# A change to a kernel

A Trainium2 kernel in raw Bass. Each change is traced through the code before it is run; then its result is given, and at the end why.

## The inputs

The reference program's inputs, by name, type and shape:

~~~text
x: float32 [16, 128, 256]
ctx_1024: float32 [16, 128, 128]
fside_BxSx2_0: float32 [16, 128, 2]
L0_attn_Wi: float32 [256, 256]
L0_attn_Wf: float32 [256, 256]
L0_attn_Wg: float32 [256, 256]
L0_attn_Wo: float32 [256, 256]
L0_attn_g_norm_weight: float32 [256]
L0_xattn_Wq: float32 [256, 256]
L0_xattn_Wkv: float32 [128, 512]
L0_xattn_Wout: float32 [256, 256]
L0_xattn_bout: float32 [256]
L0_ffn_w_gate: float32 [1024, 256]
L0_ffn_w_up: float32 [1024, 256]
L0_ffn_w_down: float32 [256, 1024]
~~~

## The kernel

This version passes the check below. Parts that the changes do not touch are left out, as marked.

~~~python
from contextlib import ExitStack
import concourse.bass as bass
from concourse import mybir
ALU = mybir.AluOpType
ACT = mybir.ActivationFunctionType
AX = mybir.AxisListType
F32 = mybir.dt.float32
F16 = mybir.dt.float16
P = 128
EPS = 1e-5
QMAX = 127.0
ROUND = 1536.0
def wait(eng, sem, value):
    if isinstance(value, int) and value <= 0:
        return
    eng.wait_ge(sem, value)
class Pipeline:
    def __init__(self, n, stages, unroll, first):
        self.n, self.stages, self.unroll, self.first = n, stages, unroll, first
    def at(self, step, s, only=None, **more):
        step(s % self.unroll, *[s - k if 0 <= s - k < self.n and (only is None or k in only) else None
                                for k in range(self.stages)], **more)
    def loop(self, eng, step):
        with eng.Fori(self.first, self.n // self.unroll) as turn:
            for u in range(self.unroll):
                step(u, *[turn * self.unroll + (u - k) for k in range(self.stages)])
def mixer_layer(nc, ctx, res, x, weights, gnw, B, S, D):
    G = 2
    NG = B // G
    DC = D // P
    GP = G * DC
    X, QS, region_w, region_g, ident, ident16, ones, K, psum, psum16, WqS, boutS, wmean = res
    ROOT = D ** -0.5
    I_, F_, G_, O_ = range(4)
    def sb(name, shape, dt=F32):
        return ctx.enter_context(nc.sbuf_tensor(name, shape, dt))
    def sem(name):
        return ctx.enter_context(nc.semaphore(name))
    n_w = 4 * DC * D
    W = region_w[:, 0:n_w].rearrange("p (n c d) -> p n c d", n=4, c=DC)
    Wlow = region_w[:, n_w:n_w + n_w // 2].bitcast(F16).rearrange("p (n c d) -> p n c d", n=4, c=DC)
    Wter = sb("Wter", [P, 4, DC, D], F16)
    WT = sb("WT", [P, DC, 4, D], F16)
# ... lines 44 to 48 left out
    junk = sb("junk", [P, 3, G, D], F16)
# ... lines 50 to 52 left out
    U = sb("U", [P, G, D], F16); XT = sb("XT", [P, G, DC, P], F16)
# ... lines 54 to 60 left out
    UO = sb("UO", [P, G, D], F16); OT = sb("OT", [P, G, DC, P], F16)
    Y = X; X1 = X
# ... lines 63 to 90 left out
    def span(t):
        return slice(t * G, (t + 1) * G) if isinstance(t, int) else bass.ds(t * G, G)
    def one(t, b):
        return slice(t * G + b, t * G + b + 1) if isinstance(t, int) else bass.ds(t * G + b, 1)
# ... lines 95 to 98 left out
    def loads(sp):
        for n, w in enumerate(weights):
            sp.dma_start(W[:, n], w.rearrange("(c p) d -> p c d", p=P)).then_inc(w_in[n], 16)
        sp.dma_start(gn[:], gnw.rearrange("(c p) -> p c", p=P), allow_slow_non_contiguous=True).then_inc(gn_in, 16)
        for n in range(4):
            sp.dma_start(X[:, 4 * n:4 * n + 4, :],
# ... lines 105 to 151 left out
    def scalar(act):
# ... lines 153 to 157 left out
        def step(_, f, m, b, c, d, e):
# ... lines 159 to 175 left out
            if e is not None:
                act.wait_ge(q_done, e + 1)
                act.activation(flat(QS[:, span(e), :]), flat(ps_y), ACT.Copy).then_inc(Q_done, 1)
            if m is not None:
                act.activation(flat(GG[:, span(m), :]), flat(ps_g), ACT.Copy)
# ... lines 181 to 194 left out
            if d is not None:
                act.wait_ge(x1T_done, d + 1)
                wait(act, q_done, d)
                act.activation(X1T[:], ps_x1t, ACT.Copy).then_inc(X1T_done, 1)
        return step
    def vector(dve):
# ... lines 201 to 221 left out
        def step(_, f, m, b, c, d, e):
            if f is not None:
                wait(dve, xT_done, f)
                for k in range(G):
                    ins = dve.tensor_scalar(U[:, k], tile(X, f, k), xq[:, one(f, k)], ROUND, ALU.mult, ALU.add)
# ... lines 227 to 251 left out
            if b is not None:
                dve.wait_ge(oo_done, b + 1)
                dve.tensor_reduce(oabs[:, span(b)], GG[:, span(b), :], AX.X, ALU.max,
# ... lines 255 to 282 left out
            if c is not None:
                dve.wait_ge(y_done, c + 1)
                for k in range(G):
                    ins = dve.scalar_tensor_tensor(out=tile(Y, c, k), in0=ps_y[:, k], scalar=do[:, one(c, k)],
                                                   in1=tile(X, c, k), op0=ALU.mult, op1=ALU.add,
# ... lines 288 to 383 left out
    def group(n):
        return slice(4 * n, 4 * n + 4)
    def x_squares(act, n):
        act.wait_ge(x_in[n], 16)
        for b in range(4 * n, 4 * n + 4):
            ins = act.activation(GG[:, b, :], X[:, b, :], ACT.Square, scale=ROOT, accum_out=xsq[:, b:b + 1])
# ... lines 390 to 396 left out
    def x_scales(dve, n):
        g, s = group(n), 5 * n
        dve.wait_ge(x_in[n], 16)
        dve.tensor_reduce(xabs[:, g], X[:, g, :], AX.X, ALU.max, apply_absolute_value=True).then_inc(xscale_done, 1)
# ... lines 401 to 414 left out
    return dict(x_squares=x_squares, x_rms=x_rms, x_scales=x_scales, loads=loads, gpsimd=gpsimd, scalar=scalar, vector=vector, tensor=tensor,
                steps=Pipeline(NG, 6, 1, 5), NG=NG, Q_done=Q_done, x1_done=x1_done, uo_done=uo_done,
# ... lines 417 to 426 left out
def attention_tables(nc, ctx, res, ctx_in, pos, Wq, Wkv, Wout, bout, B, S, D, HD):
    WqS, WkvS, WoutS, boutS, qcos, qsin, kcos, ksin, exp_scale, region_t = res
    PD = pos.shape[2]
    NF = HD // PD // 2
    A = B * PD * NF
    CD = ctx_in.shape[2]
    def sb(name, shape, dt=F32):
        return ctx.enter_context(nc.sbuf_tensor(name, shape, dt))
    def sem(name):
        return ctx.enter_context(nc.semaphore(name))
    ctx_all = region_t[:].rearrange("p (b d) -> p b d", b=B)
    pos_all = sb("pos_all", [P, B * PD])
    big = sb("big", [P, 3]); bigall = sb("bigall", [P, 3])
    sg = sb("sg", [P, 8])
# ... lines 441 to 447 stand in the diff
    def load_positions(sp):
        sp.dma_start(pos_all[:].rearrange("p (b a) -> p b a", a=PD), pos.rearrange("b s a -> s b a")).then_inc(pos_in, 16)
    def loads(sp):
        sp.dma_start(WqS[:], Wq.rearrange("(c p) d -> p c d", p=P)).then_inc(attn_in, 16)
# ... lines 452 to 458 stand in the diff
    def angles(dve):
        dve.wait_ge(pos_in, 16)
        view = arg[:, 0].rearrange("p (k f) -> p k f", f=NF)
        for f in range(NF):
            dve.tensor_scalar(view[:, :, f], pos_all[:], float(ROPE_BASE ** (-f / NF)), None,
                              ALU.mult).then_inc(step_done, 1)
        dve.wait_ge(step_done, NF)
# ... lines 466 to 469 left out
        dve.tensor_scalar(turns_i[:], turns[:], -ROUND32, None, ALU.add).then_inc(step_done, 1)
        dve.wait_ge(step_done, NF + 3)
        dve.scalar_tensor_tensor(out=arg1[:], in0=turns_i[:], scalar=-TWO_PI_HI, in1=arg[:], op0=ALU.mult,
                                 op1=ALU.add).then_inc(step_done, 1)
        dve.wait_ge(step_done, NF + 4)
        dve.scalar_tensor_tensor(out=arg2[:], in0=turns_i[:], scalar=TWO_PI_HI - TWO_PI, in1=arg1[:], op0=ALU.mult,
                                 op1=ALU.add).then_inc(step_done, 1)
# ... lines 477 to 483 stand in the diff
        dve.wait_ge(bigall_done, 1)
        dve.tensor_scalar(sg[:, 0:1], bigall[:, 0:1], D / QK_TOP, 1e-30, ALU.mult, ALU.max)
        dve.scalar_tensor_tensor(out=sg[:, 1:2], in0=bigall[:, 1:2], scalar=CD / QK_TOP, in1=bigall[:, 2:3],
                                 op0=ALU.mult, op1=ALU.mult).then_inc(step_done, 1)
        dve.wait_ge(step_done, NF + 6)
        dve.tensor_scalar(sg[:, 2:3], sg[:, 1:2], 1e-30, None, ALU.max).then_inc(step_done, 1)
        dve.wait_ge(step_done, NF + 7)
        dve.scalar_tensor_tensor(out=exp_scale[:], in0=sg[:, 0:1], scalar=float(HD) ** -0.5, in1=sg[:, 2:3],
# ... lines 492 to 498 left out
        for f, cos, sin in ((3, qcos, qsin), (4, kcos, ksin)):
            dve.tensor_scalar(cos[:], sc[:, 1], sg[:, f:f + 1], None, ALU.mult)
            pairs = sin[:].rearrange("p (a e) -> p a e", e=2)
            dve.tensor_scalar(pairs[:, :, 0], sc[:, 0], sg[:, f + 2:f + 3], None, ALU.mult)
            ins = dve.tensor_scalar(pairs[:, :, 1], sc[:, 0], sg[:, f:f + 1], None, ALU.mult)
        ins.then_inc(tables_done, 1)
    def scalar(act):
# ... lines 506 to 512 stand in the diff
    R = P // 4
    NT = H // 4
    NCH = 4
    HC = H // NCH
    NA = HD // 2
    NB = 4
    def sb(name, shape, dt=F32):
        return ctx.enter_context(nc.sbuf_tensor(name, shape, dt))
    def sem(name):
        return ctx.enter_context(nc.semaphore(name))
    CS = [sb(f"CS{i}", [P, P]) for i in range(2)]
    CT = sb("CT", [P, P])
    KS = sb("KS", [P, D])
    V = [region_g[:, i * H * R:(i + 1) * H * R].rearrange("p (h r) -> p h r", r=R) for i in range(NB)]
# ... lines 527 to 549 stand in the diff
    AT_done = sem("AT_done"); aT_done = sem("aT_done"); ATT_done = sem("ATT_done"); y_done = sem("y2_done")
    Y_done = sem("Y2_done"); mean_done = sem("mean2_done"); var_done = sem("var2_done"); t1_done = sem("t12_done")
    rstd_done = sem("rstd2_done")
    ps_L = psum[:, 0:2, :].rearrange("p b (h k) -> p b h k", k=P)
    ps_P = psum[:, 2:4, :].rearrange("p b (h k) -> p b h k", k=P)
    ps_T = psum16[:, 4, :].rearrange("p (t k) -> p t k", k=P)
    ps_m = psum16[0:H, 4, 0:P]
    ps_kv = psum[:, 5, :]
    ps_c = psum[:, 5, 0:P]
    ps_v = psum[:, 6, :].rearrange("p (n q) -> p n q", q=P)
    ps_po = psum[:, 7, :]
    ps_heads = psum[:, 7, :].rearrange("p (h r) -> p h r", r=R // 2)
    ps_at = psum[:, 7, 0:D].rearrange("p (c q) -> p c q", q=P)
# ... lines 563 to 568 stand in the diff
                i = ph % 2
                wait(sp, cT_done, t0 - 1)
                sp.dma_start(CS[i][:], ctx_in[t0]).then_inc(c_in[i], 16)
            if t3 is not None:
                i = (ph - 3) % NB
                sp.wait_ge(MT_done, t3 + 1)
                for j in range(4):
                    sp.dma_start(QT[i][R * j + 3 * HD:R * j + 3 * HD + 1, :, :],
                                 MT[NT * j:NT * j + NT, :]).then_inc(shift_in, 16)
        return step
    def gpsimd(pool):
# ... lines 580 to 582 left out
        nc.gpsimd.memset(KA[:], 0.0).then_inc(filled, 1)
        pool.wait_ge(filled, 1)
        nc.gpsimd.memset(KA[:, :, 3 * HD:3 * HD + 1], SHIFT_ROW).then_inc(filled, 1)
# ... lines 586 to 594 left out
        def step(ph, t0, t1_, t2, t3, t4, t5):
            if t0 is not None:
                wait(pool, q2_done, t0)
                rotate(QS[:, t0, :], qcos, qsin, t0, rqA, rqB, RQ, rq_prod, rq_done)
# ... lines 599 to 607 left out
            if t0 is not None:
                pool.wait_ge(k1_done, t0 + 1)
                wait(pool, kT_done, t0)
                nc.gpsimd.tensor_tensor(KA[:, :, HD:2 * HD], RK[:].rearrange("p (h d) -> p h d", d=HD),
                                        KA[:, :, 0:HD], ALU.subtract).then_inc(k2_done, 1)
# ... lines 613 to 617 left out
            if t0 is not None:
                pool.wait_ge(q1_done, t0 + 1)
                wait(pool, qT_done, t0)
                nc.gpsimd.tensor_tensor(QA[:, :, 2 * HD:3 * HD], RQ[:].rearrange("p (h d) -> p h d", d=HD),
                                        QA[:, :, 0:HD], ALU.subtract).then_inc(q2_done, 1)
        return step
    def scalar(act):
        def step(ph, t0, t1_, t2, t3, t4, t5, after_exp=None):
            def exp(t, c):
                if t is None:
                    return
                act.wait_ge(LT_done, NCH * t + c + 1)
                wait(act, pv_done, NCH * t + c - 1)
                act.activation(PB[c % 2][:], ps_P, ACT.Exp, scale=exp_scale[:, 0:1]).then_inc(exp_done, 1)
            if t0 is not None:
                act.wait_ge(cT_done, t0 + 1)
                wait(act, kv_done, t0)
                act.activation(CT[:], ps_c, ACT.Copy).then_inc(CT_done, 1)
            exp(t4, 2)
# ... lines 637 to 645 stand in the diff
                wait(act, rk_prod, t0)
                act.activation(KS[:], ps_kv[:, 0:D], ACT.Copy).then_inc(K_done, 1)
            if t4 is not None:
                act.wait_ge(pv_done, NCH * t4 + NCH)
                wait(act, poT_done, t4)
                act.activation(PO[:], ps_v, ACT.Copy).then_inc(PO_done, 1)
            if after_exp is not None:
# ... lines 653 to 662 stand in the diff
                wait(act, var_done, t5)
                act.activation(junk[:], Y[:, t5, :], ACT.Square, bias=nmean_r[:, col(t5)], scale=D ** -0.5,
                               accum_out=yvar[:, col(t5)]).then_inc(var_done, 1)
            if t4 is not None:
                act.wait_ge(aT_done, t4 + 1)
                wait(act, y_done, t4)
                act.activation(ATT[:], ps_at, ACT.Copy).then_inc(ATT_done, 1)
            exp(t3, 1)
        return step
    def vector(dve):
        dve.wait_ge(filled, 2)
        def step(ph, t0, t1_, t2, t3, t4, t5):
            def rowmax(c):
                if t2 is None:
                    return
# ... lines 678 to 693 stand in the diff
                wait(dve, AT_done, t4)
                dve.reciprocal(rs[:], ps_heads[:, :, HD]).then_inc(rs_done, 1)
            if t4 is not None:
                dve.wait_ge(rs_done, t4 + 1)
                wait(dve, aT_done, t4)
                dve.tensor_tensor(AT[:], ps_heads[:, :, 0:HD], rs[:].unsqueeze(2).broadcast_to([P, H, HD]),
                                  ALU.mult).then_inc(AT_done, 1)
            if t1_ is not None:
                dve.wait_ge(qT_done, t1_ + 1)
                dve.tensor_copy(QT[(ph - 1) % NB][:], ps_T).then_inc(QT_done, 1)
            rowmax(3)
            if t0 is not None:
                dve.wait_ge(rk_done, t0 + 1)
                wait(dve, kT_done, t0)
                ka = KA[:].rearrange("p h (r d) -> p h r d", d=HD)
                dve.tensor_copy(ka[:, :, 0:3:2], RK[:].rearrange("p (h d) -> p h d", d=HD).unsqueeze(2)
                                .broadcast_to([P, H, 2, HD])).then_inc(k1_done, 1)
            if t2 is not None:
                dve.wait_ge(max_done, NCH * t2 + NCH)
                wait(dve, mT_done, t2)
                dve.tensor_scalar(MN[:], M[:], -1.0 / SHIFT_ROW, None, ALU.mult).then_inc(mn_done, 1)
            if t5 is not None:
                dve.wait_ge(rstd_done, t5 + 1)
                dve.tensor_scalar(X2[:, t5, :], Y[:, t5, :], nmean[:, col(t5)], rstd[:, col(t5)], ALU.add,
                                  ALU.mult).then_inc(X2_done, 1)
# ... lines 719 to 722 left out
            if t0 is not None:
                dve.wait_ge(rq_done, t0 + 1)
                wait(dve, qT_done, t0)
                dve.tensor_copy(QA[:, :, 0:2 * HD].rearrange("p h (r d) -> p h r d", r=2),
                                RQ[:].rearrange("p (h d) -> p h d", d=HD).unsqueeze(2).broadcast_to([P, H, 2, HD])).then_inc(q1_done, 1)
            if t2 is not None:
                dve.wait_ge(mT_done, t2 + 1)
                wait(dve, shift_in, 64 * t2)
                dve.tensor_copy(MT[:], ps_m).then_inc(MT_done, 1)
        return step
    def tensor(pe):
        def step(ph, t0, t1_, t2, t3, t4, t5, after_exp=None):
            def logits(c):
                if t2 is None:
                    return
# ... lines 738 to 749 stand in the diff
                    return
                i = (ph - lag) % NB
# ... lines 752 to 761 stand in the diff
                    return
                if c == 0:
                    pe.wait_ge(V_done, t + 1)
                    wait(pe, PO_done, t)
                pe.wait_ge(exp_done, NCH * t + c + 1)
                for e in range(2):
                    for g in range(4):
                        h = HC * c + 2 * g + e
                        ins = pe.matmul(ps_v[R * g:R * g + R, c], V[(ph - lag) % NB][:, h],
                                        PB[c % 2][:, g // 2, 2 * (g % 2) + e],
                                        start=(e == 0), stop=(e == 1), tile_position=(0, R * g))
                ins.then_inc(pv_done, 1)
            logits(0)
            if t0 is not None:
                pe.wait_ge(c_in[ph % 2], 16 * (t0 // 2 + 1) if isinstance(t0, int) else (t0 + 2 - ph % 2) * 8)
                wait(pe, V_done, t0)
                pe.transpose(ps_c, CS[ph % 2][:], ident[:]).then_inc(cT_done, 1)
            logitsT(t4, 4, 2)
            values(t4, 4, 1)
            if t1_ is not None:
                pe.wait_ge(k2_done, t1_ + 1)
                wait(pe, MT_done, t1_ - 1)
                ka = KA[:].rearrange("p h r -> p (h r)")
                for n in range(NT):
                    ins = pe.transpose(ps_T[:, n], ka[:, n * P:(n + 1) * P], ident16[:])
                ins.then_inc(kT_done, 1)
# ... lines 788 to 790 left out
            if t0 is not None:
                pe.wait_ge(CT_done, t0 + 1)
                pe.matmul(ps_kv, CT[:], WkvS[:], start=True, stop=True).then_inc(kv_done, 1)
            logits(2)
            values(t4, 4, 3)
            if after_exp is not None:
                after_exp()
# ... lines 798 to 805 stand in the diff
                ins.then_inc(qT_done, 1)
            if t4 is not None:
                pe.wait_ge(PO_done, t4 + 1)
                wait(pe, Y_done, t4)
                for n in range(NCH):
                    ins = pe.transpose(ps_po[:, n * P:(n + 1) * P], PO[:, n], ident[:])
                ins.then_inc(poT_done, 1)
# ... lines 813 to 821 left out
            if t4 is not None:
                pe.wait_ge(ATT_done, t4 + 1)
                for n in range(DC):
                    ins = pe.matmul(ps_y, ATT[:, n], WoutS[:, n], start=(n == 0), stop=(n == DC - 1))
                ins.then_inc(y_done, 1)
            if t2 is not None:
                pe.wait_ge(mn_done, t2 + 1)
                if t1_ is not None:
                    pe.wait_ge(QT_done, t1_ + 1)
                pe.transpose(ps_m, MN[:].rearrange("p j t -> p (j t)"), ident16[:]).then_inc(mT_done, 1)
        return step
    def fill_values(pool, i):
# ... lines 834 to 845 stand in the diff
    DC, IC = D // P, I // P
    n_w = 3
    size = IC * D
    NT = 2 * n_w
    def sb(name, shape, dt=F32):
        return ctx.enter_context(nc.sbuf_tensor(name, shape, dt))
    def sem(name):
        return ctx.enter_context(nc.semaphore(name))
    raw = region_k[:, 0:n_w * size].rearrange("p (n k) -> p n k", n=n_w)
    low = region_k[:, n_w * size:n_w * size + size // 2].bitcast(F16)
    ter = region_w[:, 0:n_w * size // 2].bitcast(F16).rearrange("p (n k) -> p n k", n=n_w)
    wabs = sb("fwabs", [P, n_w]); thr = sb("fthr", [P, n_w]); nthr = sb("fnthr", [P, n_w])
    w_in = [sem(f"fw_in{n}") for n in range(n_w)]
    abs_done = sem("abs_done"); tot_done = sem("tot_done"); mean_done = sem("fmean_done"); thr_done = sem("fthr_done")
    low_done = sem("low_done"); ter_done = sem("ter_done"); T_done = sem("T_done"); WT_done = sem("fWT_done")
    WT2_done = sem("fWT2_done")
    ps_t = [psum16[:, 2 + b % 2, :] for b in range(NT)]
    ps_tot = psum[:, 7, 0:n_w]
    def loads(sp):
        for n, w in enumerate((w_gate, w_up, w_down)):
            sp.dma_start(raw[:, n].rearrange("p (c d) -> p c d", c=w.shape[0] // P),
# ... lines 867 to 871 left out
    def total(pe):
        pe.wait_ge(abs_done, n_w)
        pe.matmul(ps_tot, ones[:], wabs[:], start=True, stop=True).then_inc(tot_done, 1)
        pe.wait_ge(mean_done, 1)
    def thresholds(dve):
        dve.wait_ge(tot_done, 1)
        dve.tensor_scalar(wmean[:, 4:4 + n_w], ps_tot, 1.0 / (D * I), EPS, ALU.mult, ALU.add).then_inc(mean_done, 1)
        dve.wait_ge(mean_done, 1)
        dve.tensor_scalar(thr[:], wmean[:, 4:4 + n_w], 0.5, None, ALU.mult)
        dve.tensor_scalar(nthr[:], wmean[:, 4:4 + n_w], -0.5, None, ALU.mult).then_inc(thr_done, 1)
        dve.wait_ge(thr_done, 1)
    def ternary(dve, n):
        wait(dve, ter_done, n)
        dve.tensor_scalar(low, raw[:, n], nthr[:, n:n + 1], None, ALU.is_lt).then_inc(low_done, 1)
        dve.wait_ge(low_done, n + 1)
        dve.scalar_tensor_tensor(out=ter[:, n], in0=raw[:, n], scalar=thr[:, n:n + 1], in1=low,
                                 op0=ALU.is_gt, op1=ALU.subtract).then_inc(ter_done, 1)
    def transposes(pe, n):
        pe.wait_ge(ter_done, n_w)
# ... lines 891 to 904 left out
    def second_bank(act, n):
        act.wait_ge(T_done, 2 * n + 2)
        act.activation(FW[:, 2 * n + 1], ps_t[1], ACT.Copy).then_inc(WT2_done, 1)
    return dict(loads=loads, magnitudes=magnitudes, total=total, thresholds=thresholds, ternary=ternary,
                transposes=transposes, first_bank=first_bank, second_bank=second_bank, n_w=n_w,
                ter_done=ter_done, WT_done=WT_done, WT2_done=WT2_done)
def ffn_layer(nc, ctx, res, out, B, S, D, I):
    X2, region_q, region_g, FW, ident16, K, wmean, psum, psum16 = res
    DC, IC = D // P, I // P
# ... lines 914 to 917 left out
    def sb(name, shape, dt=F32):
        return ctx.enter_context(nc.sbuf_tensor(name, shape, dt))
    def sem(name):
        return ctx.enter_context(nc.semaphore(name))
# ... lines 922 to 924 left out
    U = sb("FU", [P, D], F16); XT = sb("FXT", [P, DC, P], F16)
    SG = region_q[:, 0:I]
    HH = region_q[:, I:3 * I].rearrange("p (b i) -> p b i", b=2)
    UH = region_q[:, 3 * I:3 * I + I // 2].bitcast(F16)
    HT = region_g[:, I:2 * I].bitcast(F16).rearrange("p (b c q) -> p b c q", b=2, q=P)
# ... lines 930 to 934 left out
    junk = region_g[:, 0:D // 2].bitcast(F16)
# ... lines 936 to 948 left out
    def col(t):
        return slice(t, t + 1) if isinstance(t, int) else bass.ds(t, 1)
    def half(n):
        return slice(n * HI, n * HI + HI)
    def sync(sp):
        with sp.Fori(0, B) as t:
            sp.wait_ge(out_done, t + 1)
            sp.dma_start(out[t], OUT[:, t, :]).then_inc(stored, 16)
        sp.wait_ge(stored, 16 * B)
    def gpsimd(pool):
        def step(ph, t0_, t1_, t2, t3, t4, t5, t6):
            if t2 is not None:
                n = 4 * t2
                pool.wait_ge(habs_done, t2 + 1)
                nc.gpsimd.tensor_tensor(t0[:, 0:1], habs[:, col(t2)], us[:, col(t2)], ALU.mult).then_inc(chain, 1)
# ... lines 964 to 969 left out
                nc.gpsimd.tensor_tensor(hs[:, col(t2)], t0[:, 2:3], wmean[:, DOWN:DOWN + 1], ALU.mult)
                pool.wait_ge(chain, n + 4)
                nc.gpsimd.tensor_tensor(hq[:, col(t2)], t0[:, 3:4], us[:, col(t2)], ALU.mult).then_inc(hscale_done, 1)
# ... lines 973 to 983 left out
    def scalar(act):
        def step(ph, t0_, t1_, t2, t3, t4, t5, t6):
            if t1_ is not None:
                for n in range(2):
                    act.wait_ge(gate_done[n], t1_ + 1)
                    wait(act, hh_done[n], t1_)
                    act.activation(SG[:, half(n)], ps_gate[n], ACT.Silu,
# ... lines 991 to 996 left out
            if t3 is not None:
                act.wait_ge(hT_done, t3 + 1)
                wait(act, y_done, t3 - 1)
                act.activation(HT[:, (ph + 1) % 2], ps_hT, ACT.Copy, bias=-ROUND).then_inc(HT_done, 1)
            if t2 is not None:
                act.wait_ge(hscale_done, t2 + 1)
                wait(act, hT_done, t2)
                act.activation(UH[:], HH[:, ph], ACT.Copy, bias=ROUND, scale=hq[:, col(t2)]).then_inc(uh_done, 1)
        return step
    def vector(dve):
        def step(ph, t0_, t1_, t2, t3, t4, t5, t6):
# ... lines 1008 to 1014 left out
            if t1_ is not None:
                hh = HH[:, (ph + 1) % 2]
                for n in range(2):
# ... lines 1018 to 1020 left out
                    dve.tensor_tensor(hh[:, half(n)], SG[:, half(n)], ps_up[n], ALU.mult).then_inc(hh_done[n], 1)
# ... lines 1022 to 1026 left out
            if t1_ is not None:
                for n in range(2):
                    dve.wait_ge(hh_done[n], t1_ + 1)
                dve.tensor_reduce(habs[:, col(t1_)], hh, AX.X, ALU.max,
# ... lines 1031 to 1036 left out
    def tensor(pe):
        def step(ph, t0_, t1_, t2, t3, t4, t5, t6):
            if t1_ is not None:
                pe.wait_ge(XT_done, t1_ + 1)
                for n in range(2):
                    for psx, w, free, done in ((ps_gate, gateT, sg_done, gate_done), (ps_up, upT, hh_done, up_done)):
                        wait(pe, free[n], t1_)
                        for c in range(DC):
                            ins = pe.matmul(psx[n], XT[:, c], w[c][:, half(n)], start=(c == 0), stop=(c == DC - 1))
# ... lines 1046 to 1058 left out
            if t4 is not None:
                pe.wait_ge(HT_done, t4 + 1)
                wait(pe, Y_done, t4)
                for c in range(IC):
                    ins = pe.matmul(ps_y, HT[:, ph, c], downT[:, c], start=(c == 0), stop=(c == IC - 1))
                ins.then_inc(y_done, 1)
        return step
    def scales(dve, group, lo, hi):
        t = slice(lo, hi)
        dve.tensor_reduce(xabs[:, t], X2[:, t, :], AX.X, ALU.max, apply_absolute_value=True).then_inc(scales_done, 1)
# ... lines 1069 to 1076 left out
    return dict(sync=sync, gpsimd=gpsimd, scalar=scalar, vector=vector, tensor=tensor, scales=scales,
                steps=Pipeline(B, 7, 2, 3))
# ... lines 1079 to 1086 left out
def decoder_layer(nc, x, ctx_in, pos, Wi, Wf, Wg, Wo, gnw, Wq, Wkv, Wout, bout, w_gate, w_up, w_down, out):
    B, S, D = x.shape
    H = 32
    HD = D // H
    I = w_gate.shape[0]
    assert S == P and ctx_in.shape[2] == P
    with ExitStack() as ctx:
        def sb(name, shape, dt=F32):
            return ctx.enter_context(nc.sbuf_tensor(name, shape, dt))
        DC = D // P
        X = sb("X", [P, B, D])
        region_q = sb("region_q", [P, B * D])
        region_k = sb("region_k", [P, 3 * 2 * I + I])
# ... lines 1100 to 1102 left out
        QS = region_q[:].rearrange("p (b d) -> p b d", b=B)
        ident = sb("ident", [P, P]); ident16 = sb("ident16", [P, P], F16); ones = sb("ones", [P, P])
        K = Constants(sb, B)
        wmean = sb("wmean", [P, 8])
        WqS = sb("WqS", [P, DC, D]); WkvS = sb("WkvS", [P, 2 * D]); WoutS = sb("WoutS", [P, DC, D])
        boutS = sb("boutS", [P, D])
        qcos = sb("qcos", [P, B * HD // 2]); qsin = sb("qsin", [P, B * HD]); kcos = sb("kcos", [P, B * HD // 2])
        ksin = sb("ksin", [P, B * HD]); exp_scale = sb("exp_scale", [P, 1])
        FW = sb("FW", [P, 6, I], F16)
        psum = ctx.enter_context(nc.psum_tensor("psum", [P, 8, 512], F32))
        psum16 = psum[:].bitcast(F16)
        tables = attention_tables(nc, ctx, (WqS, WkvS, WoutS, boutS, qcos, qsin, kcos, ksin, exp_scale, region_t),
                                  ctx_in, pos, Wq, Wkv, Wout, bout, B, S, D, HD)
        mixer = mixer_layer(nc, ctx, (X, QS, region_w, region_g, ident, ident16, ones, K, psum, psum16, WqS, boutS,
                                      wmean), x, (Wi, Wf, Wg, Wo), gnw, B, S, D)
        attn = attention_layer(nc, ctx, (X, QS, region_k, region_g, region_t, ident, ident16, K, psum, psum16, WkvS,
                                         WoutS, qcos, qsin, kcos, ksin, exp_scale), ctx_in, B, S, D, H, HD)
        ffw = ffn_weights(nc, ctx, (FW, region_k, region_w, ident16, ones, wmean, psum, psum16), w_gate, w_up, w_down,
                          D, I)
        ffn = ffn_layer(nc, ctx, (X, region_q, region_g, FW, ident16, K, wmean, psum, psum16), out, B, S, D, I)
# ... lines 1123 to 1127 left out
        F_LOOP = ffn["steps"].first * ffn["steps"].unroll
        F_ALL = B + ffn["steps"].stages - 1
        LAST_EXP = A_ALL - BESIDE + 1
        NG, NCH = mixer["NG"], attn["NCH"]
        with nc.Block() as block:
            @block.sync
            def _(sp):
                tables["load_positions"](sp)
# ... lines 1136 to 1141 stand in the diff
                attn["steps"].loop(sp, step)
                for s in range(A_END, A_ALL):
                    attn["steps"].at(step, s)
                ffn["sync"](sp)
            @block.gpsimd
# ... lines 1147 to 1153 stand in the diff
                    if s == 0:
                        mixer["x_rms"](pool, 1)
                    if s == 1:
                        mixer["x_rms"](pool, 2)
                    if s == 2:
                        mixer["x_rms"](pool, 3)
# ... lines 1160 to 1166 stand in the diff
                    attn["fill_values"](pool, k)
                mixer["steps"].at(mix, M_END)
                for k in range(BESIDE):
                    mixer["steps"].at(mix, M_END + 1 + k)
                    if k < 2:
                        pool.wait_ge(mixer["uo_done"], 2 * (k + 2) + 2 if k == 0 else NG)
                        attn["fill_values"](pool, k + 2)
                    if k == 0:
# ... lines 1175 to 1182 stand in the diff
                attn["steps"].loop(pool, att)
                feed = ffn["gpsimd"](pool)
                for s in range(A_END, A_ALL):
                    attn["steps"].at(att, s)
                    if s >= A_ALL - BESIDE:
                        ffn["steps"].at(feed, s - (A_ALL - BESIDE))
                for s in range(BESIDE, F_LOOP):
                    ffn["steps"].at(feed, s)
# ... lines 1191 to 1194 left out
            def _(act):
                act.preload_act_table_set("silu_and_others")
                mix = mixer["scalar"](act)
                tables["scalar"](act)
                mixer["x_squares"](act, 0)
                for s in range(mixer["steps"].first):
# ... lines 1201 to 1207 left out
                    if s < 2:
                        ffw["magnitudes"](act, s)
                    if s == 1:
                        ffw["magnitudes"](act, 2)
                mixer["steps"].loop(act, mix)
                mixer["steps"].at(mix, M_END)
                act.preload_act_table_set("exp_and_others")
                att = attn["scalar"](act)
# ... lines 1216 to 1227 stand in the diff
                feed = ffn["scalar"](act)
                def silu_table():
                    act.preload_act_table_set("silu_and_others")
                for s in range(A_END, A_ALL):
                    attn["steps"].at(att, s, after_exp=silu_table if s == LAST_EXP else None)
                    if s == LAST_EXP:
                        act.wait_ge(attn["rq_done"], B)
                    if s >= A_ALL - BESIDE:
# ... lines 1236 to 1242 left out
            def _(dve):
                tables["angles"](dve)
                mix = mixer["vector"](dve)
                for s in range(mixer["steps"].first):
# ... lines 1247 to 1253 left out
                    if s == 1:
                        tables["factors"](dve)
                    if s == 2:
                        ffw["thresholds"](dve)
                    if s == 3:
                        ffw["ternary"](dve, 0)
                    if s == 4:
                        ffw["ternary"](dve, 1)
                        ffw["ternary"](dve, 2)
                mixer["steps"].loop(dve, mix)
                mixer["steps"].at(mix, M_END)
                att = attn["vector"](dve)
# ... lines 1266 to 1275 stand in the diff
                feed = ffn["vector"](dve)
                for s in range(A_END, A_ALL):
                    attn["steps"].at(att, s)
                    if s >= A_ALL - BESIDE:
                        dve.wait_ge(attn["rq_done"], B)
                        ffn["steps"].at(feed, s - (A_ALL - BESIDE))
                    if s == A_END + 1:
                        dve.wait_ge(attn["X2_done"], 1 * B // 4)
                        ffn["scales"](dve, 0, 0 * B // 4, 1 * B // 4)
                    if s == A_END + 2:
                        dve.wait_ge(attn["X2_done"], 3 * B // 4)
                        ffn["scales"](dve, 1, 1 * B // 4, 3 * B // 4)
                dve.wait_ge(attn["X2_done"], 4 * B // 4)
# ... lines 1289 to 1291 left out
                ffn["steps"].loop(dve, feed)
                for s in range(B, F_ALL):
                    ffn["steps"].at(feed, s)
            @block.tensor
            def _(pe):
                mix = mixer["tensor"](pe)
                for s in range(mixer["steps"].first):
                    mixer["steps"].at(mix, s)
# ... lines 1300 to 1306 stand in the diff
                banks = mixer["banks_read"]
                pe.wait_ge(banks["i"], NG)
                pe.wait_ge(banks["g"], NG)
                for k in range(BESIDE):
                    mixer["steps"].at(mix, M_END + 1 + k)
                    ffw["transposes"](pe, k)
                    if k == 0:
                        pe.wait_ge(banks["ni"], NG)
# ... lines 1315 to 1317 left out
                        pe.wait_ge(banks["xT"], NG)
                        pe.wait_ge(banks["oT"], NG)
                    attn["steps"].at(att, k)
                mixer["steps"].at(mix, M_END + 1 + BESIDE)
                pe.wait_ge(ffw["WT_done"], ffw["n_w"])
                pe.wait_ge(ffw["WT2_done"], ffw["n_w"])
                pe.wait_ge(banks["h"], NG)
                pe.wait_ge(banks["x1T"], NG)
                pe.wait_ge(banks["y"], NG)
                pe.wait_ge(banks["q"], NG)
                for s in range(BESIDE, A_LOOP):
                    attn["steps"].at(att, s)
                attn["steps"].loop(pe, att)
                feed = ffn["tensor"](pe)
                GATE_UP = 1
                def gate_up():
                    pe.wait_ge(attn["max_done"], NCH * B)
                    pe.wait_ge(attn["exp_done"], NCH * B)
                    ffn["steps"].at(feed, GATE_UP, only=(GATE_UP,))
                for s in range(A_END, A_ALL):
                    attn["steps"].at(att, s, after_exp=gate_up if s == LAST_EXP else None)
                    if s == A_ALL - BESIDE:
                        pe.wait_ge(attn["MT_done"], B)
                    if s == A_ALL - BESIDE + 2:
                        pe.wait_ge(attn["V_done"], B)
# ... lines 1343 to 1369 left out
~~~

## The check

Each version is built for the chip and then run in the instruction-level simulator with its race detector on. The run must end, and the outputs must be finite and agree with the reference within bounds. A version can fail by a data race, a semaphore race, a deadlock, NaN or inf, wrong values, a read of memory that it has not written, or a refusal by the build. The simulator fills memory that was never written with NaN and refuses most reads of bytes that still belong to an earlier tile.

## Change 1, to the kernel above

~~~diff
--- before.py
+++ after.py
@@ -441,7 +441,7 @@
     arg = sb("arg", [P, 2, A]); turns = sb("turns", [P, 2, A]); turns_i = sb("turns_i", [P, 2, A])
     arg1 = sb("arg1", [P, 2, A]); arg2 = sb("arg2", [P, 2, A]); arg3 = sb("arg3", [P, 2, A])
     sc = sb("sc", [P, 2, A])
-    attn_in = sem("attn_in"); pos_in = sem("pos_in")
+    attn_in = sem("attn_in"); out_in = sem("out_in"); pos_in = sem("pos_in")
     big_done = sem("big_done"); bigall_done = sem("bigall_done"); step_done = sem("step_done")
     arg_done = sem("arg_done"); sin_done = sem("sin_done")
     tables_done = sem("tables_done")
@@ -452,7 +452,11 @@
         sp.dma_start(boutS[:], bout.rearrange("(a d) -> a d", a=1).broadcast_to([P, D])).then_inc(attn_in, 16)
         sp.dma_start(WkvS[:], Wkv).then_inc(attn_in, 16)
         sp.dma_start(ctx_all[:], ctx_in.rearrange("b s d -> s b d")).then_inc(attn_in, 16)
-        sp.dma_start(WoutS[:], Wout.rearrange("(c p) d -> p c d", p=P)).then_inc(attn_in, 16)
+    def load_out(sp):
+        for k in range(4):
+            for i in range(4):
+                at, head = HD * (4 * k + i), HD * (4 * i + k)
+                sp.dma_start(WoutS[at:at + HD], Wout.rearrange("(c p) d -> p c d", p=P)[head:head + HD]).then_inc(out_in, 16)
     def gpsimd(pool):
         pool.wait_ge(big_done, 3)
         nc.gpsimd.partition_all_reduce(bigall[:], big[:], P, bass.bass_isa.ReduceOp.max).then_inc(bigall_done, 1)
@@ -477,7 +481,7 @@
         dve.wait_ge(step_done, NF + 5)
         dve.tensor_scalar(arg3[:], arg2[:], PI_BELOW, -PI_BELOW, ALU.min, ALU.max).then_inc(arg_done, 1)
     def factors(dve):
-        dve.wait_ge(attn_in, 5 * 16)
+        dve.wait_ge(attn_in, 4 * 16)
         dve.tensor_reduce(big[:, 0:1], WqS[:], AX.XY, ALU.max, apply_absolute_value=True).then_inc(big_done, 1)
         dve.tensor_reduce(big[:, 1:2], WkvS[:, 0:D], AX.X, ALU.max, apply_absolute_value=True).then_inc(big_done, 1)
         dve.tensor_reduce(big[:, 2:3], ctx_all[:], AX.XY, ALU.max, apply_absolute_value=True).then_inc(big_done, 1)
@@ -506,7 +510,7 @@
         act.wait_ge(arg_done, 1)
         act.activation(sc[:], arg3[:], ACT.Sin).then_inc(sin_done, 1)
     return dict(load_positions=load_positions, loads=loads, gpsimd=gpsimd, angles=angles, factors=factors,
-                scalar=scalar, tables_done=tables_done, attn_in=attn_in)
+                scalar=scalar, tables_done=tables_done, attn_in=attn_in, load_out=load_out, out_in=out_in)
 def attention_layer(nc, ctx, res, ctx_in, B, S, D, H, HD):
     X1, QS, region_k, region_g, region_t, ident, ident16, K, psum, psum16, WkvS, WoutS, qcos, qsin, kcos, ksin, exp_scale = res
     DC = D // P
@@ -527,23 +531,22 @@
     rqA = sb("rqA", [P, D]); rqB = sb("rqB", [P, D]); rkA = sb("rkA", [P, D]); rkB = sb("rkB", [P, D])
     RQ = sb("RQ", [P, D]); RK = sb("RK", [P, D])
     QA = sb("QA", [P, H, R], F16); KA = sb("KA", [P, H, R], F16)
-    nq, nk = NT * P // 2, NT * 4 * P // 2
+    nq = NT * P // 2
     QT = [region_t[:, i * nq:(i + 1) * nq].bitcast(F16).rearrange("p (n q) -> p n q", q=P) for i in range(NB)]
-    kt_space = [sb(f"kt{i}", [P, nk])[:] for i in range(NB - 1)] + [region_k[:, 0:nk]]
-    KT = [space.bitcast(F16).rearrange("p (n j q) -> p n j q", j=4, q=P) for space in kt_space]
+    KT = [sb(f"kt{i}", [P, NT, P], F16) for i in range(NB)]
     M = sb("M", [P, 4, NT]); MN = sb("MN", [P, 4, NT], F16); MT = sb("MT", [H, P], F16)
     PB = [sb(f"PB{i}", [P, 2, HC // 2, P]) for i in range(2)]
     PO = sb("PO", [P, NCH, P]); rs = sb("rs", [P, H]); AT = sb("AT", [P, H, HD]); ATT = sb("ATT", [P, DC, P])
     Y = X1; X2 = X1
     ysum = sb("y2sum", [P, B]); nmean = sb("n2mean", [P, B]); yvar = sb("y2var", [P, B])
     rstd = sb("r2std", [P, B]); nmean_r = sb("n2mean_r", [P, B]); t1 = sb("t12", [P, 1]); junk = sb("junk2", [P, D], F16)
-    filled = sem("filled"); V_filled = sem("V_filled"); KT_filled = sem("KT_filled"); X2_done = sem("X2_done")
+    filled = sem("filled"); V_filled = sem("V_filled"); X2_done = sem("X2_done")
     c_in = [sem(f"c_in{i}") for i in range(2)]
     cT_done = sem("cT_done"); CT_done = sem("CT_done"); kv_done = sem("kv_done"); K_done = sem("K_done"); V_done = sem("V_done")
     rq_prod = sem("rq_prod"); rq_done = sem("rq_done"); rk_prod = sem("rk_prod"); rk_done = sem("rk_done")
     q1_done = sem("q1_done"); k1_done = sem("k1_done"); q2_done = sem("q2_done"); k2_done = sem("k2_done")
     kT_done = sem("kT_done"); qT_done = sem("qT_done"); QT_done = sem("QT_done")
-    KT_low_done = sem("KT_low_done"); KT_high_done = sem("KT_high_done")
+    KT_done = sem("KT_done")
     L_done = sem("L_done"); max_done = sem("max_done"); mn_done = sem("mn_done"); mT_done = sem("mT_done")
     MT_done = sem("MT_done"); shift_in = sem("shift_in"); LT_done = sem("LT_done"); exp_done = sem("exp_done")
     pv_done = sem("pv_done"); PO_done = sem("PO_done"); poT_done = sem("poT_done"); rs_done = sem("rs_done")
@@ -563,6 +566,8 @@
     ps_y = psum[:, 7, 0:D]
     def col(t):
         return slice(t, t + 1) if isinstance(t, int) else bass.ds(t, 1)
+    def slots(c):
+        return 4 * (c // 2), 2 * (c % 2)
     def sync(sp):
         def step(ph, t0, t1_, t2, t3, t4, t5):
             if t0 is not None:
@@ -637,9 +642,7 @@
             if t1_ is not None:
                 act.wait_ge(kT_done, t1_ + 1)
                 wait(act, LT_done, NCH * (t1_ - 3))
-                for j in range(2, 4):
-                    ins = act.activation(KT[(ph - 1) % NB][R * j:R * j + R, :, j], ps_T[R * j:R * j + R], ACT.Copy)
-                ins.then_inc(KT_high_done, 1)
+                act.activation(KT[(ph - 1) % NB][:], ps_T, ACT.Copy).then_inc(KT_done, 1)
             exp(t4, 3)
             if t0 is not None:
                 act.wait_ge(kv_done, t0 + 1)
@@ -653,10 +656,14 @@
                 after_exp()
             if t0 is not None:
                 vt = V[ph][:].rearrange("p (g e) r -> p g (e r)", e=2)
-                vs = ps_kv[:, D:2 * D].rearrange("p (g e d) -> p g e d", e=2, d=HD)
+                vs = ps_kv[:, D:2 * D].rearrange("p (h d) -> p h d", d=HD)
+                vs = vs.rearrange("p (a g e k) d -> p a k g e d", a=2, e=2, k=4)
+                pairs = vt.rearrange("p (a k g) r -> p a k g r", a=2, k=4)
                 wait(act, pv_done, NCH * (t0 - 3))
-                act.activation(vt[:, :, 0:HD], vs[:, :, 0], ACT.Copy)
-                act.activation(vt[:, :, R + R // 2:R + R // 2 + HD], vs[:, :, 1], ACT.Copy).then_inc(V_done, 1)
+                for half in range(2):
+                    act.activation(pairs[:, half, :, :, 0:HD], vs[:, half, :, :, 0], ACT.Copy)
+                    ins = act.activation(pairs[:, half, :, :, R + R // 2:R + R // 2 + HD], vs[:, half, :, :, 1], ACT.Copy)
+                ins.then_inc(V_done, 1)
             exp(t3, 0)
             if t5 is not None:
                 act.wait_ge(mean_done, t5 + 1)
@@ -678,16 +685,10 @@
                 dve.wait_ge(L_done, NCH * t2 + c + 1)
                 if c == 0:
                     wait(dve, mn_done, t2)
-                dve.tensor_reduce(M[:, :, 2 * c:2 * c + 2].rearrange("p j n -> p n j"), ps_L, AX.X,
-                                  ALU.max).then_inc(max_done, 1)
+                n, j = slots(c)
+                dve.tensor_reduce(M[:, j:j + 2, n:n + 4], ps_L, AX.X, ALU.max).then_inc(max_done, 1)
             rowmax(0)
             rowmax(1)
-            if t1_ is not None:
-                dve.wait_ge(kT_done, t1_ + 1)
-                wait(dve, LT_done, NCH * (t1_ - 3))
-                for j in range(2):
-                    ins = dve.tensor_copy(KT[(ph - 1) % NB][R * j:R * j + R, :, j], ps_T[R * j:R * j + R])
-                ins.then_inc(KT_low_done, 1)
             rowmax(2)
             if t4 is not None:
                 dve.wait_ge(poT_done, t4 + 1)
@@ -738,12 +739,14 @@
                 i = (ph - 2) % NB
                 if c == 0:
                     pe.wait_ge(QT_done, t2 + 1)
-                    pe.wait_ge(KT_low_done, t2 + 1)
-                    pe.wait_ge(KT_high_done, t2 + 1)
+                    pe.wait_ge(KT_done, t2 + 1)
                 wait(pe, max_done, NCH * t2 + c)
-                for b in range(2):
-                    n = 2 * c + b
-                    ins = pe.matmul(ps_L[:, b], QT[i][:, n], KT[i][:, n], start=True, stop=True)
+                n, j = slots(c)
+                for k in range(4):
+                    for b in range(2):
+                        rows = slice(R * (j + b), R * (j + b) + R)
+                        ins = pe.matmul(ps_L[:, b, k], QT[i][rows, n + k], KT[i][rows, n + k], start=True, stop=True,
+                                        tile_position=(R * (j + b), 0))
                 ins.then_inc(L_done, 1)
             def logitsT(t, lag, c):
                 if t is None:
@@ -752,10 +755,12 @@
                 if c == 0:
                     pe.wait_ge(shift_in, 64 * t + 64)
                 wait(pe, exp_done, NCH * t + c)
-                for b in range(2):
-                    for j in range(4):
-                        n = 2 * c + b
-                        ins = pe.matmul(ps_P[:, b, j], KT[i][:, n, j], QT[i][:, n], start=True, stop=True)
+                n, j = slots(c)
+                for k in range(4):
+                    for b in range(2):
+                        rows = slice(R * (j + b), R * (j + b) + R)
+                        ins = pe.matmul(ps_P[:, b, k], KT[i][rows, n + k], QT[i][rows, n + k], start=True, stop=True,
+                                        tile_position=(R * (j + b), 0))
                 ins.then_inc(LT_done, 1)
             def values(t, lag, c):
                 if t is None:
@@ -798,8 +803,7 @@
             logitsT(t3, 3, 0)
             if t1_ is not None:
                 pe.wait_ge(q2_done, t1_ + 1)
-                pe.wait_ge(KT_low_done, t1_ + 1)
-                pe.wait_ge(KT_high_done, t1_ + 1)
+                pe.wait_ge(KT_done, t1_ + 1)
                 qa = QA[:].rearrange("p h r -> p (h r)")
                 for n in range(NT):
                     ins = pe.transpose(ps_T[:, n], qa[:, n * P:(n + 1) * P], ident16[:])
@@ -834,12 +838,8 @@
         nc.gpsimd.memset(V[i], 0.0).then_inc(V_filled, 1)
         pool.wait_ge(V_filled, 2 * i + 1)
         nc.gpsimd.memset(V[i].rearrange("p (g e) r -> p g (e r)", e=2)[:, :, HD:2 * R:R + R // 2], 1.0).then_inc(V_filled, 1)
-    def fill_keys(buffers):
-        for i in buffers:
-            nc.gpsimd.memset(kt_space[i], 0.0).then_inc(KT_filled, 1)
     return dict(sync=sync, gpsimd=gpsimd, scalar=scalar, vector=vector, tensor=tensor, fill_values=fill_values,
-                fill_keys=fill_keys, steps=Pipeline(B, 6, NB, 2), NCH=NCH, V_filled=V_filled,
-                KT_filled=KT_filled, X2_done=X2_done, rq_done=rq_done, MT_done=MT_done, max_done=max_done,
+                steps=Pipeline(B, 6, NB, 2), NCH=NCH, V_filled=V_filled, X2_done=X2_done, rq_done=rq_done, MT_done=MT_done, max_done=max_done,
                 exp_done=exp_done, V_done=V_done, PO_done=PO_done)
 def ffn_weights(nc, ctx, res, w_gate, w_up, w_down, D, I):
     FW, region_k, region_w, ident16, ones, wmean, psum, psum16 = res
@@ -1136,6 +1136,7 @@
                 mixer["loads"](sp)
                 tables["loads"](sp)
                 ffw["loads"](sp)
+                tables["load_out"](sp)
                 step = attn["sync"](sp)
                 for s in range(A_LOOP):
                     attn["steps"].at(step, s)
@@ -1147,7 +1148,6 @@
             def _(pool):
                 mix = mixer["gpsimd"](pool)
                 att = attn["gpsimd"](pool)
-                attn["fill_keys"]((0, 1, 2))
                 mixer["x_rms"](pool, 0)
                 for s in range(mixer["steps"].first):
                     mixer["steps"].at(mix, s)
@@ -1160,7 +1160,7 @@
                     if s == 1:
                         tables["gpsimd"](pool)
                     if s == 2:
-                        pool.wait_ge(tables["attn_in"], 5 * 16)
+                        pool.wait_ge(tables["attn_in"], 4 * 16)
                 mixer["steps"].loop(pool, mix)
                 for k in range(2):
                     pool.wait_ge(mixer["uo_done"], 2 * k + 2)
@@ -1175,8 +1175,6 @@
                         pool.wait_ge(tables["tables_done"], 1)
                     pool.wait_ge(mixer["Q_done"], k // 2 + 1)
                     attn["steps"].at(att, k)
-                pool.wait_ge(ffw["ter_done"], ffw["n_w"])
-                attn["fill_keys"]((3,))
                 pool.wait_ge(mixer["Q_done"], NG)
                 for s in range(BESIDE, A_LOOP):
                     attn["steps"].at(att, s)
@@ -1216,12 +1214,10 @@
                 for k in range(BESIDE):
                     mixer["steps"].at(mix, M_END + 1 + k)
                     act.wait_ge(attn["V_filled"], 2 * k + 2)
-                    act.wait_ge(attn["KT_filled"], 2)
                     attn["steps"].at(att, k)
                     ffw["second_bank"](act, k)
                 mixer["steps"].at(mix, M_END + 1 + BESIDE)
                 act.wait_ge(attn["V_filled"], 2 * BESIDE + 2)
-                act.wait_ge(attn["KT_filled"], 4)
                 for s in range(BESIDE, A_LOOP):
                     attn["steps"].at(att, s)
                 attn["steps"].loop(act, att)
@@ -1266,10 +1262,8 @@
                 for k in range(BESIDE):
                     mixer["steps"].at(mix, M_END + 1 + k)
                     ffw["first_bank"](dve, k)
-                    dve.wait_ge(attn["KT_filled"], 2)
                     attn["steps"].at(att, k)
                 dve.wait_ge(mixer["x1_done"], NG)
-                dve.wait_ge(attn["KT_filled"], 4)
                 for s in range(BESIDE, A_LOOP):
                     attn["steps"].at(att, s)
                 attn["steps"].loop(dve, att)
@@ -1300,7 +1294,7 @@
                     if s == 2:
                         ffw["total"](pe)
                     if s == 3:
-                        pe.wait_ge(tables["attn_in"], 5 * 16)
+                        pe.wait_ge(tables["attn_in"], 4 * 16)
                 mixer["steps"].loop(pe, mix)
                 mixer["steps"].at(mix, M_END)
                 att = attn["tensor"](pe)
~~~

### Trace

1. The diff, hunk by hunk.
 - 441: new semaphore `out_in`.
 - 452: `loads` drops the WoutS DMA. New `load_out` issues 16 DMAs of HD rows each on `out_in`.
 - 477, 1160, 1300: `attn_in` thresholds go from 5*16 to 4*16.
 - 506: `load_out` and `out_in` enter the returned dict.
 - 527: KT becomes four [P, NT, P] F16 tensors; `kt_space` and its region_k part go, and `KT_done` replaces three semaphores.
 - 563: `slots(c)`.
 - 637: one ACT copy of ps_T into KT.
 - 653: V is filled in permuted head order.
 - 678: rowmax writes M in the new order, and the DVE half of the KT copy goes.
 - 738, 752: logits use row tiles into banks 0,1 and 2,3.
 - 798: the PE waits on `KT_done`.
 - 834, 1147, 1175, 1216, 1266: `fill_keys` and the KT_filled waits go.
 - 1136: `tables["load_out"](sp)` comes after the ffn loads.

2. Shapes. H=32, and `ps_kv` is one bank of 512 fp32, matching 2D; so D=256, HD=8, DC=2, R=32, NT=8, HC=8, NCH=4.

3. Do the row tiles hold the right heads? `slots` gives (0,0), (0,2), (4,0), (4,2) for c=0..3. In `logits(c)` the head at ps_L[:, b, k] is 4(n+k)+(j+b). Partitions R*(j+b) to +R of slice n+k of QT and KT hold exactly that head, from the transpose of `(h r)`. The old form used zeros to keep the other three heads out; a 32-row contraction needs none. Removing the zero fill is therefore sound, and the new copy writes all of [P, NT, P] before any read.

4. Do different row tiles meet in one PSUM bank? At c=0, tiles 0 and 32 write banks 0 and 1. At c=1, tiles 64 and 96 write those banks again. Between them stands `wait(pe, max_done, NCH * t2 + c)`, which needs rowmax(c-1) complete, and that followed `L_done` on the last matmul; matmuls complete in program order. Within one c each bank gets one row tile. The same holds for banks 2,3 through `wait(pe, exp_done, NCH * t + c)`. The tile rows 0/32/64/96 match the operands' start partitions, as the Trainium skill's TensorE page on row tiling asks.

5. Rowmax order: `M[:, j:j + 2, n:n + 4]` is [P,2,4], indexed (b,k), for head 4(n+k)+(j+b). MN flattened is row 8*(j+b)+(n+k) of MT, and the sync step sends MT[8j:8j+8] to QT row 32j+24. Each head gets its own shift. Over c=0..3 all 32 cells are written once.

6. V order: `values(c)` pairs slot s=8c+2g+e with PB[:, g//2, 2*(g%2)+e], so s=8c+4b+k. The head wanted is 16(c//2)+4k+2(c%2)+b. For slot 13: c=1, b=1, k=1, giving head 7. In the fill, pair index 6 with e=1 is a=0, k'=3, g=0; the source `(a g e k)` is 0+0+4+3 = 7. Slot 20: c=2, b=1, k=0, head 17; pair 10, e=0 gives a=1, k'=1, g=0, source 16+1 = 17. These agree. The copies are [P,4,2,8] from PSUM to SBUF, two halves covering 16 pairs.

7. Wout order: AT column 8s+d is transposed into ATT chunk s//16, row 8(s%16)+d. Slot 4k'+k in a chunk is head 4k+k'. `load_out` puts `head = HD * (4 * i + k)` at `HD * (4 * k + i)`, the same map. Values would be right if the rows have landed.

8. KT reuse. ACT writes KT[(ph-1)%4] after `kT_done >= t1+1` and `LT_done >= 4(t1-3)`, that is, all logitsT of step t1-4, which used the same slot. ps_T is overwritten by the Q transposes only after `pe.wait_ge(KT_done, t1_ + 1)`. The removed DVE block took its kT_done and LT_done waits with it; these guarded only its own read of ps_T and write of KT. The DVE QT copy has `qT_done`, and the k1 write of KA waits on `kT_done` itself. For deadlock: ACT reaches the KT copy after exp(t4,2), whose logitsT(t4,2) the PE issues before the K transposes. No cycle appears.

9. region_k is no longer touched by attention, so the removed `ter_done` wait on gpsimd guarded only the old fill. SBUF use shrinks.

10. `attn_in` now: WqS, boutS, WkvS, ctx_all make four DMAs, 64. `4 * 16` is the full total, so it shows all four landed.

11. Who waits for WoutS? Its writers are 16 DMAs adding 16 each, total 256 on `out_in`. The reader is `ins = pe.matmul(ps_y, ATT[:, n], WoutS[:, n], ...)`, behind `pe.wait_ge(ATT_done, t4 + 1)`. Before the change the PE's `attn_in` wait at s == 3 covered it with 5*16. Now that wait is 4*16 and cannot include WoutS. Within the diff `out_in` appears at its creation, in `.then_inc(out_in, 16)` and in the dict only. Left-out lines are unchanged, and the name did not exist before, so none of them can wait on it.

12. Is there an indirect order? SP issues `load_out`, then the attention steps with `sp.dma_start(CS[i][:], ctx_in[t0]).then_inc(c_in[i], 16)`, and the PE waits on c_in. SP itself never waits on `out_in`. The Trainium skill's DMA page notes that increments are strongly ordered per SDMA engine, so the later c_in or shift_in count might happen to cover these rows on the chip. The same page says completion is not FIFO per issuing engine and that the ordering an author has is the DMA's own completion semaphore. No wait names it, so the first ps_y matmul at t4=0 reads WoutS unordered with its 16 writes. In time the rows have probably landed by then, so wrong values or NaN are less likely than a detector report.

13. Weighing: head permutation, row tiles, banks and KT reuse all close. The fault is the missing wait for WoutS, present on every schedule and met at the first output projection. The forecast is a data race between the `load_out` DMAs and the PE's read of WoutS. The remaining doubt is whether the detector takes same-queue DMA increments as ordering.

Verdict before the run: it fails with a data race (chance of passing: 6 in 100).

### Result

The version failed with a semaphore race.

~~~text
SemaphoreRace: The program ends on core 0 but no engine of the core is ordered after these semaphore increments. Wait for each on core 0 before the program ends (a plain Pool drain also waits for Pool's own DMAs):
  semaphore $101 out_in: SP (I-69) (incremented it to 16), SP (I-70) (incremented it to 32), SP (I-71) (incremented it to 48), 12 more, and last SP (I-84) (incremented it to 256)
~~~

## Trying a fix

Step 11 found it: `out_in`, semaphore $101, climbs to 256 through SP's I-69 to I-84, and nothing waits for it. The PE, sole printed reader of `WoutS`, must wait for all 256 before attention step 4, where t4 becomes 0.

~~~diff
--- before.py
+++ after.py
@@ -1320,4 +1320,5 @@
                 pe.wait_ge(banks["y"], NG)
                 pe.wait_ge(banks["q"], NG)
+                pe.wait_ge(tables["out_in"], 16 * 16)
                 for s in range(BESIDE, A_LOOP):
                     attn["steps"].at(att, s)
~~~

The PE now follows all 16 increments of `out_in`, so both the program end and the first `WoutS` matmul are ordered after the DMAs. SP issues them before any attention DMA, so a deadlock is unlikely. `BESIDE` is likely 3, which puts the wait before t4=0. The remaining risk is a second fault in the row tiles or head order that the first report hid; the trace's checks of both close, so a pass is expected. Chance of passing: 88 in 100.

The patched version passed the check.

The run confirms that a PE wait for the full count clears the report; the patched version was not run on a chip. The patch cures the fault. Its wait stands before step `BESIDE`, earlier than the first `ps_y` matmul needs. The definition of `BESIDE` is left out, but printed lines fix it at 3: the four `fill_values` calls raise `V_filled` to 8, which must reach `2 * BESIDE + 2`, and `second_bank` runs once per step in `range(BESIDE)` and must raise `WT2_done` to `n_w`, which is 3. "The PE must wait" is too strong: ACT could wait before `then_inc(ATT_done, 1)`, which the PE awaits, and a wait directly before the `ps_y` matmuls would also do.

## Why change 1 failed

The message gives the deciding rule: at the program's end some engine must be ordered after every DMA's increment. Before the change, the fifth `attn_in` increment had waits for `5 * 16`. Harm on a chip is unclear: the Trainium skill's DMA page makes a DMA's own semaphore the author's ordering, but lands an increment after its engine's earlier writes, so later 128-partition `c_in` counts probably cover these rows.

The trace in hindsight. Step 11 found the real omission. Steps 12 and 13 then chose the wrong class. Step 12 mentioned the strongly ordered increments but set them aside without following them, so its claim that the first `ps_y` matmul reads `WoutS` unordered with the 16 writes does not follow. Each `WoutS[at:at + HD]` DMA spans 8 partitions, so at most 8 SDMA engines. The later `sp.dma_start(CS[i][:], ctx_in[t0]).then_inc(c_in[i], 16)` spans 128 partitions, so 16 engines, and the PE waits for its full count before it reads `WoutS`. That path is likely why no data race was reported, though the message does not say so.

Step 13 left this as "the remaining doubt" and did not ask what the never-awaited semaphore itself means. The check lists a semaphore race, and the zero waits against 16 increments were already on the page. That fault was certain, while the data race depended on how the queue is treated. The closings on head order, row tiles and KT reuse agree with the patched version, which keeps those lines and passed.

To carry over. When a DMA is moved to a new semaphore, find the wait for its full count. If none exists, and neither a plain Pool drain (for Pool's own DMAs) nor a later DMA on the same queue orders an engine after its increments, forecast the unawaited increments first, and check whether later DMAs on the same queue cover the data before claiming a data race.
